# A change to a kernel

A Trainium2 kernel in raw Bass. Each change is traced through the code before it is run; then its result is given, and at the end why.

## The inputs

From the reference program:

~~~python
kernel_name = 'mk_xattn_ffn_d4_seqx_r8_0f51ea'
~~~

The reference program's inputs, by name, type and shape:

~~~text
x: float32 [32, 64, 128]
ctx_1024: float32 [32, 64, 128]
mask_BxS2_bf1: bool [32, 64]
mask_BxSxS2_bk0: bool [32, 64, 64]
L0_xattn_Wq: float32 [128, 128]
L0_xattn_bq: float32 [128]
L0_xattn_Wk: float32 [128, 128]
L0_xattn_bk: float32 [128]
L0_xattn_Wv: float32 [128, 128]
L0_xattn_bv: float32 [128]
L0_xattn_Wo: float32 [128, 128]
L0_xattn_bo: float32 [128]
L0_ffn_w1: float32 [128, 512]
L0_ffn_b1: float32 [512]
L0_ffn_w2: float32 [512, 128]
L0_ffn_b2: float32 [128]
L1_xattn_ln_gamma: float32 [128]
L1_xattn_ln_beta: float32 [128]
L1_xattn_w_q: float32 [128, 1024]
L1_xattn_w_kv: float32 [128, 2048]
L1_xattn_w_out: float32 [1024, 128]
L1_xattn_b_out: float32 [128]
L1_xattn_gate: float32 [1]
L1_ffn_router_w: float32 [128, 14]
L1_ffn_router_b: float32 [14]
L1_ffn_shared_w1: float32 [2, 128, 128]
L1_ffn_shared_b1: float32 [2, 128]
L1_ffn_shared_w2: float32 [2, 128, 128]
L1_ffn_shared_b2: float32 [2, 128]
L1_ffn_routed_w1: float32 [14, 128, 128]
L1_ffn_routed_b1: float32 [14, 128]
L1_ffn_routed_w2: float32 [14, 128, 128]
L1_ffn_routed_b2: float32 [14, 128]
L2_xattn_Wg: float32 [128, 8]
L2_xattn_bg: float32 [8]
L2_xattn_W1: float32 [8, 128, 512]
L2_xattn_b1: float32 [8, 512]
L2_xattn_W2: float32 [8, 512, 128]
L2_xattn_b2: float32 [8, 128]
L2_ffn_w_router: float32 [8, 128]
L2_ffn_w_gate: float32 [8, 352, 128]
L2_ffn_w_up: float32 [8, 352, 128]
L2_ffn_w_down: float32 [8, 128, 352]
L3_xattn_Wq: float32 [128, 128]
L3_xattn_Wk: float32 [128, 128]
L3_xattn_Wv: float32 [128, 128]
L3_xattn_Wo: float32 [128, 128]
L3_ffn_w_gate: float32 [384, 128]
L3_ffn_w_up: float32 [384, 128]
L3_ffn_w_down: float32 [128, 384]
~~~

## The kernel

This version passes the check below. Parts that the changes do not touch are left out, as marked.

~~~python
from contextlib import ExitStack
import concourse.bass as bass
from concourse import mybir
ALU = mybir.AluOpType
ACT = mybir.ActivationFunctionType
F32 = mybir.dt.float32
F32R = mybir.dt.float32r
U8 = mybir.dt.uint8
U32, I32 = mybir.dt.uint32, mybir.dt.int32
AX = mybir.AxisListType.X
P = 128
B, S, D = 32, 64, 128
TOK = B * S
NT = TOK // P
GT = 4
NG = NT // GT
GW = GT * P
H = 16
HP = H // 2
TILE = P
NTILE = 2 * TOK // TILE + 7
NB = NTILE + 1
CH = 8
NCH = 2 * NT // CH
# ... lines 25 to 43 left out
        self.tensor = self.vector = self.scalar = self.gpsimd = self.sync = None
        self.done = None
def tile_of(x, t):
    return x[:, bass.ds(t, 1), :].rearrange("p a d -> p (a d)")
def columns(x, t, n):
# ... lines 49 to 54 stand in the diff
    def __call__(self, n):
        return self.sem, self.base + n
CONTINUED = {"routed_hidden_in_psum": "hidden_in_psum", "routed_hidden": "h_ready", "routed_y_in_psum": "y_in_psum",
             "routed_weights_high": "w_high_ready", "routed_weights_split": "w_split", "routed_combined": "combined",
             "routed_rows_turned": "xnT_in_psum", "routed_rows_split": "xnT_ready", "routed_y": "on_ready",
# ... lines 60 to 63 left out
class Shared:
    def __init__(self, nc, ctx):
        self.nc, self.ctx, self.counted = nc, ctx, {}
    def sb(self, name, shape, dt=F32):
        return self.ctx.enter_context(self.nc.sbuf_tensor(name, shape, dt))
# ... lines 69 to 72 left out
    def counted_semaphore(self, name, total):
        if not total:
            return Signal(None, 0)
        name = CONTINUED.get(name, name)
        sem, base = self.counted.get(name) or (self.sem(name), 0)
        self.counted[name] = (sem, base + total)
        return Signal(sem, base)
class Norm:
    def __init__(self, sh, sb, tag, m, kind="norm"):
        self.st, self.mv = sb(f"{tag}_stats", [P, 2, 6]), sb(f"{tag}_meanvar", [P, 2, 2])
# ... lines 83 to 85 left out
        self.rstd_ready = sh.counted_semaphore(f"{kind}_rstd_ready", NT)
        self.nhalf, self.passed = m.nhalf, m.passed
    def stats(self, dve, x, t, p):
        if past(t, 2):
            dve.wait_ge(*self.rstd_ready(t - 1))
        dve.bn_stats(self.st[:, p, :], x).then_inc(self.stats_chain.sem, 1)
        dve.wait_ge(*self.stats_chain(2 * t + 1))
        apart(dve, self)
        dve.bn_aggr(self.mv[:, p, :], self.st[:, p, :]).then_inc(self.stats_chain.sem, 1)
        dve.wait_ge(*self.stats_chain(2 * t + 2))
        dve.tensor_scalar(self.ve[:, p, :], self.mv[:, p, 1:2], EPS, None, ALU.add).then_inc(self.var_ready.sem, 1)
    def rstd(self, pool, t, p, applied):
# ... lines 98 to 100 left out
        pool.tensor_tensor(self.rs[:, p, :], self.ve[:, p, :], self.nhalf[:, :], ALU.pow).then_inc(self.rstd_ready.sem, 1)
    def apply(self, dve, out, x, t, p):
        dve.wait_ge(*self.rstd_ready(t + 1))
        return dve.tensor_scalar(out, x, self.mv[:, p, 0:1], self.rs[:, p, 0:1], ALU.subtract, ALU.mult)
class NormAll:
    def __init__(self, sh, m, split):
# ... lines 107 to 109 left out
        self.rstd_ready = sh.counted_semaphore("all_rstd_ready", NG)
        self.xn_ready = sh.counted_semaphore("all_xn_ready", NG)
        self.xnT_ps = sh.counted_semaphore("all_xnT_in_psum", NG)
        self.xnT_ready = sh.counted_semaphore("all_xnT_ready", NG)
# ... lines 114 to 117 left out
    def tile_stats(self, dve, t):
        out = self.m.stats[:, bass.ds(t, 1), :].rearrange("p o s -> p (o s)")
        dve.bn_stats(out, tile_of(self.m.X, t)).then_inc(self.seen.sem, 1)
    def stats(self, dve, g, seen=False):
        m = self.m
        ts = slice(g * GT, (g + 1) * GT)
# ... lines 124 to 127 left out
    def aggregate(self, dve, g):
        m = self.m
        ts = slice(g * GT, (g + 1) * GT)
        dve.wait_ge(*self.seen(g * GT + GT))
        for t in range(g * GT, (g + 1) * GT):
            dve.bn_aggr(m.meanvar[:, t, :], m.stats[:, t, :]).then_inc(self.aggregated.sem, 1)
        dve.wait_ge(*self.aggregated(g * GT + GT))
        dve.tensor_scalar(m.vareps[:, ts], m.meanvar[:, ts, 1], EPS, None, ALU.add).then_inc(self.var_ready.sem, 1)
    def rstd(self, pool, g):
        m = self.m
        ts = slice(g * GT, (g + 1) * GT)
        pool.wait_ge(*self.var_ready(g + 1))
        pool.tensor_tensor(m.rstd[:, ts], m.vareps[:, ts], m.nhalf[:, :].broadcast_to([P, GT]),
                           ALU.pow).then_inc(self.rstd_ready.sem, 1)
    def apply(self, dve, g):
        m = self.m
        dve.wait_ge(*self.rstd_ready(g + 1))
        for i in range(GT):
# ... lines 146 to 151 stand in the diff
        if g:
            pe.wait_ge(*self.xnT_ready(g))
        for i in range(GT):
            tr = pe.transpose(self.bank[:, i * P:(i + 1) * P], self.m.xn[:, g * GT + i, :], self.m.ident[:, :])
        tr.then_inc(self.xnT_ps.sem, 1)
    def evacuate(self, act, g):
        act.wait_ge(*self.xnT_ps(g + 1))
        cols = slice(g * GW, (g + 1) * GW)
        if self.split:
            act.activation(self.split[0][:, cols], self.bank, ACT.Copy)
        act.activation(self.m.XNT[:, cols], self.bank, ACT.Copy).then_inc(self.xnT_ready.sem, 1)
    def low_part(self, pool, g):
        pool.wait_ge(*self.xnT_ready(g + 1))
        cols = slice(g * GW, (g + 1) * GW)
        hi, lo = self.split
        pool.tensor_tensor(lo[:, cols], self.m.XNT[:, cols], hi[:, cols], ALU.subtract).then_inc(self.split_ready.sem, 1)
def small_head_attention(sh, m, tag, start, w, bias):
    nc = sh.nc
    dh = D // H
    scale = float(dh) ** -0.5
    L = Layer()
    with ExitStack() as scope:
        def sb(name, shape, dt=F32):
            return scope.enter_context(nc.sbuf_tensor(f"{tag}_{name}", shape, dt))
        norm = Norm(sh, sb, f"{tag}_ln", m)
        xn = sb("xn", [P, 2, P])
# ... lines 178 to 189 left out
    J0, J1 = m.banks[0], m.banks[1]
    pS, pP, pO, J2 = m.wide[0], m.wide[1], m.banks[6], m.banks[7]
    sv = pS.rearrange("p a (h k) -> p (a h) k", k=S)
    signal = sh.counted_semaphore
    vones = signal("vones_set", 5)
    xn_ready, xnT_ready, xnT_ps = signal("xn_ready", NT), signal("xnT_ready", NT), signal("xnT_in_psum", NT)
    L.norm = norm
    q_ps, q_ready = signal("q_in_psum", NT), signal("q_ready", NT)
    k_ps, k_ready, kexp_ready = signal("k_in_psum", NT), signal("k_ready", NT), signal("kexp_ready", NT)
# ... lines 199 to 207 left out
    def tensor(pe):
        m.begin(pe, start)
        pe.wait_ge(*m.weights0)
        def turn_x(t, p):
            pe.wait_ge(*xn_ready(t + 1))
            if past(t, 1):
                pe.wait_ge(*q_ready(t))
            else:
                pe.wait_ge(*k_ready(1))
            pe.transpose(J0[:, 0:P], xn[:, p, :], m.ident[:, :]).then_inc(xnT_ps.sem, 1)
# ... lines 218 to 229 left out
        def keys(t, p):
            if past(t, 1):
                pe.wait_ge(*xnT_ready(t))
            pe.matmul(J0[:, 0:P], w["k"], columns(m.ctxT, t, P), start=True, stop=True).then_inc(k_ps.sem, 1)
# ... lines 234 to 252 left out
        def turn_out(t, p):
# ... lines 254 to 256 left out
            pe.transpose(J2[:, 0:P], on[:, p, :], m.ident[:, :]).then_inc(oT_ps.sem, 1)
        def queries(t, p, last=False):
            pe.wait_ge(*xnT_ready(t + 1))
            if not last:
                pe.wait_ge(*k_ready(t + 2))
            pe.matmul(J0[:, 0:P], w["q"], xnT[:, p, :], start=True, stop=True).then_inc(q_ps.sem, 1)
# ... lines 263 to 297 left out
    def scalar(act):
        m.begin(act, start)
        def evac(dst, src, ready, n, done, bias=None):
            act.wait_ge(*ready(n))
            if bias is None:
                act.activation(dst, src, ACT.Copy).then_inc(done.sem, 1)
            else:
                act.activation(dst, src, ACT.Identity, bias=bias).then_inc(done.sem, 1)
        def values(t, p):
# ... lines 307 to 311 left out
            for u in range(2):
                rows = slice(u * S, (u + 1) * S)
                act.activation(vbd[rows, p, :, u::2, 0:dh], J1[rows, 0:P].rearrange("p (b c d) -> p b c d", b=2, d=dh),
                               ACT.Copy).then_inc(v_ready.sem, 1)
        def step(n, p):
            q = 1 - p
            if live(n - 1):
                t = n - 1
                if past(t, 2):
                    act.wait_ge(*q_ps(t - 1))
# ... lines 322 to 344 left out
            if live(n - 2):
                act.wait_ge(*sub_ready(n - 1))
                pr = prob[:, p].rearrange("p h k -> p (h k)")
                act.activation(pr, pr, ACT.Exp, scale=scale).then_inc(prob_ready.sem, 1)
# ... lines 349 to 351 left out
    def gpsimd(pool):
# ... lines 353 to 359 left out
        def step(n, p):
            if live(n + 1):
                norm.rstd(pool, n + 1, 1 - p, xn_ready)
            if live(n):
                t = n
                pool.wait_ge(*k_ready(t + 1))
# ... lines 366 to 375 left out
                pool.tensor_copy(ctx1[:, p, :], columns(m.ctxT, t, P)).then_inc(ctx1_ready.sem, 1)
                if bias["o"] is not None:
                    if isinstance(t, int) and t == 0:
                        pool.wait_ge(*m.weights0)
                    pool.wait_ge(*xn_ready(t + 1))
                    xt = tile_of(m.X, t)
                    pool.tensor_tensor(xt, xt, bias["o"], ALU.add).then_inc(x_plus_bias.sem, 1)
        norm.rstd(pool, 0, 0, xn_ready)
        pipeline(pool, step, LO, HI, END)
    def vector(dve):
        m.begin(dve, start)
        def step(n, p):
# ... lines 388 to 418 left out
            if live(n):
                if past(n, 2):
                    dve.wait_ge(*xnT_ps(n - 1))
                norm.apply(dve, xn[:, p, :], tile_of(m.X, n), n, p).then_inc(xn_ready.sem, 1)
# ... lines 423 to 430 left out
class AheadOfAttention:
    def __init__(self, sh, m, w, store):
# ... lines 433 to 435 left out
        self.k_ps, self.k_ready = sh.counted_semaphore("k_in_psum", NG), sh.counted_semaphore("k_ready", NG)
# ... lines 437 to 443 left out
    def keep_keys(self, act):
        for g in range(NG):
            act.wait_ge(*self.k_ps(g + 1))
            act.activation(self.kT[:, g * GW:(g + 1) * GW], self.m.banks[2 + g], ACT.Copy).then_inc(self.k_ready.sem, 1)
# ... lines 448 to 462 left out
    def keep_values(self, act):
        for g in range(NG):
            act.wait_ge(*self.v_ps(g + 1))
            act.activation(self.v[:, g * GT:(g + 1) * GT, :, :].rearrange("p t b f -> p (t b f)"), self.m.banks[6 + g % 2],
                           ACT.Copy).then_inc(self.v_ready.sem, 1)
def prepared_attention(sh, m, tag, masks, w, ahead):
    nc = sh.nc
    dh = D // H
    scale = float(dh) ** -0.5
    L = Layer()
    with ExitStack() as scope:
        def sb(name, shape, dt=F32):
            return scope.enter_context(nc.sbuf_tensor(f"{tag}_{name}", shape, dt))
# ... lines 476 to 484 left out
    norm = NormAll(sh, m, None)
    norm.bank = m.banks[5]
    L.norm = norm
    pS, pP, pO, J2 = (m.pair0, m.wide[0]), m.wide[1], m.banks[6], m.banks[7]
    free = m.all_written["E3"]
    signal = sh.counted_semaphore
    vones = signal("vones_set", 5)
    q_ps, q_all = signal("q_in_psum", NG), signal("q_ready", NG)
# ... lines 493 to 500 left out
    def tensor(pe):
        pe.wait_ge(*free)
        pe.wait_ge(*masks)
        def queries(g):
            norm.turn(pe, g)
            pe.wait_ge(*norm.xnT_ready(g + 1))
            if g >= 2:
                pe.wait_ge(*q_all(g - 1))
            pe.matmul(m.banks[6 + g % 2], w["q"], m.XNT[:, g * GW:(g + 1) * GW], start=True, stop=True
                      ).then_inc(q_ps.sem, 1)
        def scores(t, p):
# ... lines 512 to 520 left out
            for b in range(2):
                for u in range(2):
                    rows = slice(u * S, (u + 1) * S)
# ... lines 524 to 527 left out
        def turn_out(t, p):
# ... lines 529 to 531 left out
            pe.transpose(J2[:, 0:P], on[:, p, :], m.ident[:, :]).then_inc(oT_ps.sem, 1)
# ... lines 533 to 548 left out
        def turn_probs(t, p):
# ... lines 550 to 552 left out
            for c in range(HP):
                tr = pe.transpose(pP[:, c // 4, c % 4 * P:c % 4 * P + P],
                                  prob[:, p, 2 * c:2 * c + 2, :].rearrange("p h k -> p (h k)"), m.ident[:, :])
                if c % 4 == 3:
                    tr.then_inc(probT_ps.sem, 1)
        def step(n, p):
# ... lines 559 to 561 left out
            if live(n - 3):
                turn_out(n - 3, q)
            if live(n - 2):
                weigh_values(n - 2, p)
            if live(n - 3):
# ... lines 567 to 573 stand in the diff
        scores(1, 1)
        queries(3)
# ... lines 576 to 586 stand in the diff
            for u in range(2):
                rows = slice(u * S, (u + 1) * S)
                act.activation(vbd[rows, p, :, u::2, 0:dh],
                               ahead.v[rows, bass.ds(t, 1), :, :].rearrange("p o b (c d) -> p (o b) c d", d=dh),
                               ACT.Copy).then_inc(vbd_ready.sem, 1)
        def exps(t, p):
            act.wait_ge(*sub_ready(t + 1))
            pr = prob[:, p].rearrange("p h k -> p (h k)")
            act.activation(pr, pr, ACT.Exp, scale=scale).then_inc(prob_ready.sem, 1)
        def step(n, p):
            q = 1 - p
            if live(n - 3):
                t = n - 3
                act.wait_ge(*oT_ps(t + 1))
                if past(t, 2):
                    act.wait_ge(*out_ps(t - 1))
                act.activation(oT[:, q, :], J2[:, 0:P], ACT.Copy).then_inc(oT_ready.sem, 1)
            if live(n - 1):
                values(n - 1, q)
            if live(n - 1):
                t = n - 1
                if past(t, 2):
                    act.wait_ge(*o_ps(t - 1))
                for half in range(2):
                    act.wait_ge(*probT_ps(2 * t + half + 1))
                    act.activation(probT[:, q, 4 * half:4 * half + 4, :].rearrange("p c q -> p (c q)"), pP[:, half, :],
# ... lines 613 to 623 stand in the diff
        pool.memset(vbd[:, :, :, :, :].rearrange("p a b h d -> p (a b h d)"), 0.0).then_inc(vones.sem, 1)
        for u in range(2):
            for a in range(2):
                pool.wait_ge(*vones(1 + 2 * u + a))
                pool.memset(vbd[u * S:(u + 1) * S, a, :, u::2, dh:dh + 1], 1.0).then_inc(vones.sem, 1)
        pool.wait_ge(*vones(5))
        pool.wait_ge(*ahead.k_ready(NG))
        def spread_keys(t, p):
            if past(t, 2):
                pool.wait_ge(*scores_ready(t - 1))
            for b in range(2):
                kk = ahead.kT[:, bass.ds(t * P + b * S, S)].rearrange("p (o k) -> p o k", o=1)
# ... lines 636 to 639 left out
        def queries(t, p):
            pool.wait_ge(*q_all(t // GT + 1 if isinstance(t, int) and t < LO else NG))
            pool.tensor_copy(qT[:, p, :], columns(m.XNT, t, P)).then_inc(qT_ready.sem, 1)
        def step(n, p):
            if live(n):
                spread_keys(n, p)
                queries(n, p)
        for t in range(2):
            spread_keys(t, t)
        for g in range(3):
            norm.rstd(pool, g)
        for t in range(2):
            queries(t, t)
        norm.rstd(pool, 3)
        pipeline(pool, step, LO, HI, NT, 2)
        for g in range(NG - 1):
# ... lines 656 to 661 stand in the diff
        def step(n, p):
            q = 1 - p
            if live(n - 4):
                t = n - 4
                dve.wait_ge(*out_ps(t + 1))
                xt = tile_of(m.X, t)
# ... lines 668 to 682 left out
            if live(n - 5):
                dve.wait_ge(*x_done(n - 4))
                after.tile_stats(dve, n - 5)
            if isinstance(n, int) and n >= NT:
                for g in {NT: (0, 1), NT + 1: (2,)}.get(n, ()):
                    after.aggregate(dve, g)
# ... lines 689 to 701 left out
def wide_head_attention(sh, m, tag, start, w):
    nc = sh.nc
    dh = 64
    scale = float(dh) ** -0.5
    L = Layer()
    with ExitStack() as scope:
        def sb(name, shape, dt=F32):
            return scope.enter_context(nc.sbuf_tensor(f"{tag}_{name}", shape, dt))
# ... lines 710 to 712 left out
        xn = sb("xn", [P, 2, P])
# ... lines 714 to 726 left out
    J0, J1 = m.banks[0], m.banks[1]
# ... lines 728 to 734 left out
    signal = sh.counted_semaphore
    x1_ready, xn_ready, xnT_ready, xnT_ps = signal("x1_ready", NT), signal("xn_ready", NT), signal("xnT_ready", NT), signal("xnT_in_psum", NT)
    q_ps, q_ready = signal("q_in_psum", 2 * NT), signal("q_ready", 2 * NT)
    k_ps, k_ready = signal("k_in_psum", 2 * NT), signal("k_ready", 2 * NT)
# ... lines 739 to 750 left out
    def tensor(pe):
# ... lines 752 to 762 left out
        def values(t, p):
            pe.wait_ge(*ctx1_ready(t + 1))
            wv = w["v"].rearrange("p (c u d) -> p c u d", u=2, d=dh)
            for b in range(2):
                if before_end(t, 2):
                    pe.wait_ge(*k_ready(2 * t + b + 5))
# ... lines 769 to 776 left out
        def turn_x(t, p):
            pe.wait_ge(*xn_ready(t + 1))
            if past(t, 2):
                pe.wait_ge(*v_ready(2 * t - 2))
            else:
                pe.wait_ge(*k_ready(2 * t + 2))
            pe.transpose(J0[:, 0:P], xn[:, p, :], m.ident[:, :]).then_inc(xnT_ps.sem, 1)
        def queries(t, p):
            pe.wait_ge(*xnT_ready(t + 1))
            for j in range(2):
                if j == 0:
                    if past(t, 2):
                        pe.wait_ge(*v_ready(2 * t - 3))
                    else:
                        pe.wait_ge(*k_ready(2 * t + 1))
                for c in range(4):
                    cc = 4 * j + c
                    mm = pe.matmul((J1, J0)[j][:, c * P:(c + 1) * P], w["q"][:, cc * P:(cc + 1) * P], xnT[:, p, :],
                                   start=True, stop=True)
                mm.then_inc(q_ps.sem, 1)
        def scores(t, p):
            pe.wait_ge(*q_ready(2 * t + 2))
            pe.wait_ge(*k_ready(2 * t + 2))
# ... lines 800 to 874 left out
    def scalar(act):
        m.begin(act, start)
        def step(n, p):
            q = 1 - p
            if live(n - 1):
                t = n - 1
                act.wait_ge(*xnT_ps(t + 1))
                if past(t, 2):
                    act.wait_ge(*q_ps(2 * t - 2))
                act.activation(xnT[:, q, :], J0[:, 0:P], ACT.Identity, bias=w["beta"],
                               scale=w["gamma"]).then_inc(xnT_ready.sem, 1)
            if live(n - 3):
# ... lines 887 to 889 left out
                for half in range(2):
                    act.wait_ge(*probT_ps(2 * t + half + 1))
                    act.activation(probT[:, q, 4 * half:4 * half + 4, :].rearrange("p c q -> p (c q)"),
                                   pP[:, half, :], ACT.Copy).then_inc(probT_ready.sem, 1)
            if live(n - 1):
# ... lines 895 to 897 left out
                for j in range(2):
                    act.wait_ge(*q_ps(2 * t + j + 1))
                    act.activation(qT[:, q, 4 * j:4 * j + 4, :].rearrange("p c q -> p (c q)"), (J1, J0)[j],
                                   ACT.Copy).then_inc(q_ready.sem, 1)
            if live(n - 4):
# ... lines 903 to 905 left out
                for j in range(2):
                    act.wait_ge(*oT_ps(2 * t + j + 1))
                    act.activation(oT[:, p, 4 * j:4 * j + 4, :].rearrange("p c q -> p (c q)"), pP[:, j, :],
                                   ACT.Copy).then_inc(oT_ready.sem, 1)
            if live(n):
# ... lines 911 to 913 left out
                for j in range(2):
                    act.wait_ge(*k_ps(2 * t + j + 1))
                    act.activation(kT[:, p, 4 * j:4 * j + 4].rearrange("p c b k -> p (c b k)"), (J1, J0)[j],
                                   ACT.Copy).then_inc(k_ready.sem, 1)
            if live(n - 2):
                act.wait_ge(*sub_ready(n - 1))
                pr = prob[:, p].rearrange("p h k -> p (h k)")
                act.activation(pr, pr, ACT.Exp, scale=scale).then_inc(prob_ready.sem, 1)
# ... lines 922 to 924 left out
    def gpsimd(pool):
        m.begin(pool, start)
        def context(t, p):
            if past(t, 2):
                pool.wait_ge(*v_ps(2 * t - 2))
            pool.tensor_copy(ctx1[:, p, :], columns(m.ctxT, t, P)).then_inc(ctx1_ready.sem, 1)
# ... lines 931 to 945 left out
    def vector(dve):
        m.begin(dve, start)
        def step(n, p):
            q = 1 - p
            if live(n):
                outer.apply(dve, x1[:, p, :], tile_of(m.X, n), n, p).then_inc(x1_ready.sem, 1)
# ... lines 952 to 985 left out
                dve.scalar_tensor_tensor(out=xt, in0=tmp[:, p, :], scalar=w["gate"], in1=xt, op0=ALU.mult,
                                         op1=ALU.add).then_inc(x_done.sem, 1)
# ... lines 988 to 1011 left out
def experts(sh, m, tag, start, spec):
    nc = sh.nc
    E, C, gated, router, ER = spec["E"], spec["C"], spec.get("gated"), spec.get("router"), spec.get("ER", 0)
# ... lines 1015 to 1020 left out
        def sb(name, shape, dt=F32):
            return scope.enter_context(nc.sbuf_tensor(f"{tag}_{name}", shape, dt))
# ... lines 1023 to 1038 left out
    J0, J1 = m.banks[0], m.banks[1]
    norm = NormAll(sh, m, (XH, XL))
    xn, XNT, xn_ready, xnT_ready = m.xn, m.XNT, norm.xn_ready, norm.xnT_ready
    begun, after, beside = spec.get("begun", 0), spec.get("then_norm"), spec.get("beside")
    ring = m.banks[2:6]
    pair = [m.banks[2:4], m.banks[4:6], [J0, J1]]
    Y = [m.banks[6], m.banks[7]]
    signal = sh.counted_semaphore
# ... lines 1047 to 1058 left out
    a_ps, s_ready, h_ready, y_ps, combined = (signal("hidden_in_psum", units * C), signal("silu_ready", units * C if gated else 0), signal("h_ready", units * C),
                                              signal("y_in_psum", units), signal("combined", units))
    L.done = combined(units)
    L.norm = norm
# ... lines 1063 to 1132 left out
    def residual(pool, g):
        pool.wait_ge(*xn_ready(g + 1))
        xg, ng = (x[:, g * GT:(g + 1) * GT, :] for x in (m.X, xn))
# ... lines 1136 to 1143 left out
    norm.route = None
    norm.residual = residual
# ... lines 1146 to 1255 left out
    def scalar(act):
# ... lines 1257 to 1274 left out
        def one(e, p):
            if not gated:
                act.wait_ge(*w_loaded[p](loads(e, p)))
            def first(g):
                u = NG * e + g
                for c in range(C):
# ... lines 1281 to 1287 left out
                    else:
# ... lines 1289 to 1291 left out
                        act.activation(h[:, g % 2, c, :], ring[(C * g + c) % 4], spec["func"],
                                       bias=spec["b1"][:, bass.ds(e * C + c, 1)]).then_inc(h_ready.sem, 1)
# ... lines 1294 to 1351 left out
    def vector(dve):
# ... lines 1353 to 1372 left out
        dve.wait_ge(*xn_ready(NG))
# ... lines 1374 to 1411 left out
        if not router:
            dve.wait_ge(*xn_ready(NG))
# ... lines 1414 to 1420 left out
        def one(e, p):
# ... lines 1422 to 1433 left out
            def second(e, p, g):
# ... lines 1435 to 1439 left out
                if has(e, 1):
                    dve.wait_ge(*combined(u - NG + 1))
                if not router:
                    xg = m.X[:, g * GT:(g + 1) * GT, :].rearrange("p t d -> p (t d)")
                    dve.tensor_tensor(xg, xg, y_bank(e, g), ALU.add).then_inc(combined.sem, 1)
                    return
                for i in range(GT):
                    t = g * GT + i
                    st = dve.scalar_tensor_tensor(out=m.X[:, t, :], in0=y_bank(e, g)[:, i * P:(i + 1) * P],
                                                  scalar=gates[:, t, bass.ds(e, 1)], in1=m.X[:, t, :],
                                                  op0=ALU.mult, op1=ALU.add)
                st.then_inc(combined.sem, 1)
            def next_norm(g):
                dve.wait_ge(*combined(NG * e + g + 1))
# ... lines 1454 to 1464 left out
        def middle():
            if router and spec.get("b2"):
                dve.wait_ge(*combined(NG * (E - 2) - 1))
                for g in range(NG):
                    dve.wait_ge(*b2_ps(g + 1))
                    xg = m.X[:, g * GT:(g + 1) * GT, :].rearrange("p t d -> p (t d)")
                    dve.tensor_tensor(xg, xg, J1[:, :], ALU.add).then_inc(b2_added.sem, 1)
# ... lines 1472 to 1475 left out
class Dispatch:
    def __init__(self, sh, m, tag, E, like=None):
        self.m, self.E = m, E
        signal = sh.counted_semaphore
# ... lines 1480 to 1510 left out
        self.exp_in, self.exp_out, self.gate_ready = signal("route_exp_in", 1), signal("route_exp_out", 1), signal("route_gate_ready", 1)
# ... lines 1512 to 1551 left out
    def gate_exps(self, act):
        act.wait_ge(*self.exp_in(1))
        act.activation(self.gate[:, 1, :], self.gate[:, 1, :], ACT.Exp).then_inc(self.exp_out.sem, 1)
    def gates(self, dve):
# ... lines 1556 to 1558 left out
        dve.tensor_tensor(self.gate[:, 1, :], self.gate[:, 1, :], self.gate[:, 0, :], ALU.mult
                          ).then_inc(self.gate_ready.sem, 1)
# ... lines 1561 to 1597 left out
    def places(self, dve, j):
        m, p = self.m, j % 2
        ks = slice(j * CH, (j + 1) * CH)
# ... lines 1601 to 1616 left out
    def table_products(self, pe, bank, j):
        p = j % 2
        pe.wait_ge(*self.ab_ready(j + 1))
        for k in range(CH):
            mm = pe.matmul(bank[:, 0:NB], self.Bm[:, p, k, :], self.A[:, p, k, :], start=j == 0 and k == 0,
                           stop=j == NCH - 1 and k == CH - 1, skip_group_check=True)
        mm.then_inc(self.ab_used.sem, 1)
    def table(self, act, bank):
        act.wait_ge(*self.ab_used(NCH))
        act.activation(self.owner[:, :], bank[:, 0:NB], ACT.Copy).then_inc(self.owner_ready.sem, 1)
# ... lines 1627 to 1637 left out
class NormRows(NormAll):
    def __init__(self, sh, m):
        self.seen = sh.counted_semaphore("all_stats", NT)
        self.aggregated = sh.counted_semaphore("all_aggregated", NT)
        self.var_ready = sh.counted_semaphore("all_var_ready", NG)
# ... lines 1643 to 1648 stand in the diff
    def __init__(self, sh, sb, E, C):
        self.first, self.last = sb("E3_first", [P, E, 2 * C * P]), sb("E3_last", [P, E, C, D])
        self.E, self.C = E, C
        self.zeroed = sh.counted_semaphore("E3_raw_zeroed", 1)
        self.raw_here = [sh.counted_semaphore(f"routed_raw_here{k}", 80 * (E // 2)) for k in range(2)]
        self.in_psum, self.ready = sh.counted_semaphore("routed_w_turned_in_psum", 3 * E), sh.counted_semaphore("routed_w_turned", 3 * E)
    def begin(self, raw, src, bank, ident):
        self.raw, self.src, self.bank, self.ident = raw, src, bank, ident
# ... lines 1657 to 1670 left out
    def turn(self, pe, q):
# ... lines 1672 to 1675 left out
        for c in range(self.C):
            tr = pe.transpose(self.bank[:, c * P:(c + 1) * P], self.raw[:, e % 2, k, c * P:(c + 1) * P], self.ident)
        tr.then_inc(self.in_psum.sem, 1)
    def keep(self, act, q):
# ... lines 1680 to 1683 left out
        act.activation(dst, self.bank[:, 0:n], ACT.Copy).then_inc(self.ready.sem, 1)
def dispatched_experts(sh, m, tag, start, spec):
    nc = sh.nc
    E, C, gated, disp = spec["E"], spec["C"], spec.get("gated"), spec["dispatch"]
    W1, W2, back, turns = spec["w1"], spec["w2"], spec["back"], spec.get("turns")
    L = Layer()
    with ExitStack() as scope:
        def sb(name, shape, dt=F32):
            return scope.enter_context(nc.sbuf_tensor(f"{tag}_{name}", shape, dt))
        xg, XT = sb("rows", [P, 4, D]), sb("XT", [P, 2, TILE])
# ... lines 1694 to 1697 left out
        if turns:
            turns.begin(sb("raw", [P, 2, 3, 3 * P]), spec["turn_from"], m.banks[5], m.ident[:, :])
    norm = NormAll(sh, m, None) if gated else NormRows(sh, m)
    xn_ready = norm.xn_ready
    T, Y, J1 = m.banks[0:2], m.banks[6:8], m.banks[1]
    rows, yrows = m.rows_dram, m.y_dram
    signal = sh.counted_semaphore
# ... lines 1705 to 1707 left out
    x_here = [signal(f"routed_rows_here{k}", 16 * uses(4, k)) for k in range(4)]
    xT_ps, xT_ready = signal("routed_rows_turned", NTILE), signal("routed_rows_split", NTILE)
    a_ps, h_ready, s_ready = signal("routed_hidden_in_psum", (2 if gated else 1) * NTILE), signal("routed_hidden", NTILE), signal("routed_silu", NTILE if gated else 0)
    w_ready = signal("routed_weights_ready", NTILE)
# ... lines 1712 to 1717 stand in the diff
    L.norm = norm
    m.split_free, m.weights_here = [], []
    def turned_at(n):
        return n - 2 if turns and 0 <= n - 2 < 3 * turns.E else None
    def sync(sp):
        for g in range(NG):
            sp.wait_ge(*xn_ready(g + 1))
            sp.dma_start(rows[g * GW:(g + 1) * GW, :].rearrange("(t p) d -> p t d", p=P),
                         m.xn[:, g * GT:(g + 1) * GT, :]).then_inc(rows_stored.sem, 16)
# ... lines 1727 to 1732 left out
        for g in range(NG):
            for k in range(2):
                at = k * TOK + g * GW
                sp.dma_start(back[:, k, g * GT:(g + 1) * GT, :],
                             yrows[at:at + GW, :].rearrange("(t p) d -> p t d", p=P)).then_inc(y_here[g].sem, 16)
    def tensor(pe):
        if spec.get("late"):
# ... lines 1740 to 1753 stand in the diff
        pe.wait_ge(*spec["weights_here"])
        def turn(i):
            pe.wait_ge(*x_here[i % 4](16 * (i // 4 + 1)))
            if i >= 2:
                pe.wait_ge(*xT_ready(i - 1))
            pe.transpose(T[i % 2][:, 0:P], xg[:, i % 4, :], m.ident[:, :]).then_inc(xT_ps.sem, 1)
# ... lines 1760 to 1777 left out
        def second(i):
            p = i % 2
            e = pe.value_load(disp.expert[0:1, i:i + 1], min_val=0, max_val=E - 1)
            pe.wait_ge(*h_ready(i + 1))
            if i >= 2:
                pe.wait_ge(*y_out(i - 1))
            for c in range(C):
                mm = pe.matmul(Y[p][:, 0:P], h[:, p, c, :],
# ... lines 1786 to 1791 stand in the diff
            if i + 1 < NTILE:
                turn(i + 1)
            if i >= 1:
                second(i - 1)
# ... lines 1796 to 1808 stand in the diff
        act.wait_ge(*disp.expert_ready(1))
        def rows_turned(i):
            act.wait_ge(*xT_ps(i + 1))
            if i >= 2:
                act.wait_ge(*a_ps(2 * i - 2))
            act.activation(XT[:, i % 2, :], T[i % 2][:, 0:P], ACT.Copy).then_inc(xT_ready.sem, 1)
        def weights(i):
            e = act.value_load(disp.expert[0:1, i:i + 1], min_val=0, max_val=E - 1)
            if i >= 2:
                act.wait_ge(*a_ps(2 * i - 2))
            act.activation(WE[:, i % 2, :], W1[:, bass.ds(e, 1), :].rearrange("p o f -> p (o f)"), ACT.Copy).then_inc(w_ready.sem, 1)
# ... lines 1820 to 1826 left out
        def hidden(i):
            p = i % 2
            e = act.value_load(disp.expert[0:1, i:i + 1], min_val=0, max_val=E - 1)
# ... lines 1830 to 1832 left out
            for c in range(C):
                ac = act.activation(h[:, p, c, :], m.banks[2 + i % 3][:, c * P:(c + 1) * P], spec["func"],
                                    bias=spec["b1"][:, bass.ds(e * C + c, 1)])
            ac.then_inc(h_ready.sem, 1)
        if gated:
# ... lines 1838 to 1844 left out
                if i + 1 < NTILE:
                    rows_turned(i + 1)
            disp.gate_exps(act)
        else:
            for i in range(NTILE):
# ... lines 1850 to 1855 stand in the diff
        if gated:
            for j in range(NCH):
                disp.owners(pool, j)
        m.begin(pool, start)
        if turns:
            turns.zero(pool)
        pool.wait_ge(*disp.token_ready(1))
        pool.wait_ge(*rows_stored(16 * NG))
        def fetch(i):
            if i >= 4:
                pool.wait_ge(*xT_ps(i - 3))
            pool.indirect_dma_start(out=xg[:, i % 4, :], out_offset=None, in_=rows[:, :],
                                    in_offset=bass.IndirectOffsetOnAxis(ap=disp.token_of[:, i:i + 1], axis=0)
                                    ).then_inc(x_here[i % 4].sem, 16)
        def send(i):
            pool.wait_ge(*y_out(i + 1))
            if i == 0:
                pool.wait_ge(*disp.place_ready(1))
            pool.indirect_dma_start(out=yrows[:, :], in_=y[:, i % 3, :], in_offset=None,
                                    out_offset=bass.IndirectOffsetOnAxis(ap=disp.place_of[:, i:i + 1], axis=0)
                                    ).then_inc(y_sent[i % 3].sem, 16)
        for i in range(3):
            fetch(i)
        for i in range(NTILE + 2):
            if i + 3 < NTILE:
                fetch(i + 3)
# ... lines 1882 to 1887 stand in the diff
            disp.slots(dve, J1)
            for j in range(NCH):
                disp.places(dve, j)
            disp.experts_of_tiles(dve)
            disp.indices(dve)
        m.begin(dve, start)
        dve.wait_ge(*disp.expert_ready(1))
# ... lines 1895 to 1899 left out
        def weights(i):
            e = dve.value_load(disp.expert[0:1, i:i + 1], min_val=0, max_val=E - 1)
# ... lines 1902 to 1913 left out
        def output(i):
            if not gated:
                e = dve.value_load(disp.expert[0:1, i:i + 1], min_val=0, max_val=E - 1)
# ... lines 1917 to 1938 left out
                spec["prepare"](dve, i - 4)
        output(NTILE - 1)
        disp.gates(dve)
        dve.wait_ge(*disp.gate_ready(1))
# ... lines 1943 to 1961 stand in the diff
    nc = sh.nc
    C = 3
    K = C * NG
    QMAX = 32767.0
    L = Layer()
    with ExitStack() as scope:
        def sb(name, shape, dt=F32):
            return scope.enter_context(nc.sbuf_tensor(f"{tag}_{name}", shape, dt))
        G, U, SG = (sb(name, [P, K, GW]) for name in ("gate", "up", "sig"))
        am = sb("amax", [P, 5, 2 * K])
        a1, b1 = sb("amax_rows", [P, 5]), sb("amax_all", [P, 5])
        scale, inv = sb("scale", [P, 5]), sb("inv", [P, 5])
        by_gated = sb("gated_scale_by_qmax", [P, 1])
    J0, J1 = m.banks[0], m.banks[1]
    norm = NormAll(sh, m, None)
    L.norm = norm
    xn, XNT, xn_ready, xnT_ready = m.xn, m.XNT, norm.xn_ready, norm.xnT_ready
    signal = sh.counted_semaphore
# ... lines 1980 to 2005 left out
    def tensor(pe):
# ... lines 2007 to 2010 left out
        def spread_max(r):
            pe.wait_ge(*rows_max(r + 1))
            pe.transpose(J0[0:1, 0:P], a1[:, r:r + 1], m.ident[:, :]).then_inc(turned.sem, 1)
            pe.wait_ge(*one_max(r + 1))
            pe.matmul(J1[:, 0:1], m.ones[0:1, :], b1[0:1, r:r + 1], start=True, stop=True).then_inc(spread_ps.sem, 1)
# ... lines 2016 to 2038 left out
    def scalar(act):
        m.begin(act, start)
        for g in range(NG):
            norm.evacuate(act, g)
        def gate_up(g):
            for j in range(2 * C):
                act.wait_ge(*gu_ps(2 * C * g + j + 1))
                apart(act, m)
                act.activation(piece((G, U)[j // C], C * g + j % C), m.banks[2 + j], ACT.Copy).then_inc(gu_here.sem, 1)
        with act.Fori(0, NG) as g:
            gate_up(g)
        def scaled(x, r, done):
            act.activation(x, x, ACT.Identity, bias=m.round[:, 0:1], scale=inv[:, r:r + 1]).then_inc(done.sem, 1)
        act.wait_ge(*inv_set(G_ + 1))
        act.wait_ge(*gu_here(2 * K))
        def gate_pass(n):
            if on(n):
                scaled(piece(G, n), G_, g_a)
            if on(n - 1):
                act.wait_ge(*g_q(n))
                apart(act, m)
                act.activation(piece(SG, n - 1), piece(G, n - 1), ACT.Sigmoid).then_inc(sig.sem, 1)
            if on(n - 2):
                act.wait_ge(*sig(n - 1))
                apart(act, m)
                act.activation(piece(SG, n - 2), piece(SG, n - 2), ACT.Identity, bias=m.round[:, 0:1],
                               scale=65536.0).then_inc(sig_a.sem, 1)
        passes(act, gate_pass, K, 2)
        act.wait_ge(*inv_set(S_ + 1))
        with act.Fori(0, K) as k:
            scaled(piece(G, k), S_, gs_a)
        act.wait_ge(*o_inv(1))
        with act.Fori(0, K) as k:
            scaled(piece(G, k), O_, o_a)
# ... lines 2073 to 2086 left out
    def vector(dve):
        m.begin(dve, start)
        norm.aggregate(dve, NG - 1)
        def greatest_x(g):
            dve.wait_ge(*xn_ready(g + 1))
# ... lines 2092 to 2097 left out
        def find_scale(r, src, seen, count, by=1.0 / QMAX):
# ... lines 2099 to 2103 left out
            dve.tensor_scalar(scale[:, r:r + 1], J1[:, 0:1], by, 1e-12, ALU.mult, ALU.max).then_inc(scale_set.sem, 1)
            dve.wait_ge(*scale_set(r + 1))
            dve.reciprocal(inv[:, r:r + 1], scale[:, r:r + 1]).then_inc(inv_set.sem, 1)
# ... lines 2107 to 2109 left out
        def quantise_x(n):
# ... lines 2111 to 2115 left out
            if not isinstance(n, int) or n >= 1:
                dve.wait_ge(*x_a(n))
                quantise(dve, columns(XNT, n - 1, GW), X_).then_inc(x_q.sem, 1)
# ... lines 2119 to 2149 left out
        dve.tensor_scalar(by_gated[:, :], scale[:, S_:S_ + 1], 1.0 / QMAX, None, ALU.mult).then_inc(by_gated_set.sem, 1)
# ... lines 2151 to 2165 left out
        dve.tensor_tensor(inv[:, O_:O_ + 1], inv[:, O_:O_ + 1], scale[:, S_:S_ + 1], ALU.mult).then_inc(o_inv.sem, 1)
# ... lines 2167 to 2169 left out
        for g in range(NG):
            dve.wait_ge(*y_ps(g + 1))
            xg = m.X[:, g * GT:(g + 1) * GT, :].rearrange("p t d -> p (t d)")
            dve.tensor_tensor(xg, xg, m.banks[2 + g % 2], ALU.add).then_inc(x_done.sem, 1)
    L.tensor, L.scalar, L.gpsimd, L.vector = tensor, scalar, gpsimd, vector
    return L
def late_preparation(sh, m, ins, load):
# ... lines 2177 to 2192 left out
    def vector(dve, n):
# ... lines 2194 to 2200 left out
        if n == 2:
            dve.tensor_scalar(m.hidden_keys[:, :, :], m.valid[:, :, :], -1.0, 1.0, ALU.mult, ALU.add).then_inc(mask_set, 1)
            dve.tensor_scalar(m.hidden_square[:, :], m.ident[:, :], NEG, None, ALU.mult).then_inc(mask_set, 1)
# ... lines 2204 to 2222 left out
    def tensor(pe):
        for k in range(4):
            tr = pe.transpose(m.banks[0][:, k * P:(k + 1) * P], w3_raw[:, k, :], m.ident[:, :])
        tr.then_inc(turned_ps, 1)
        pe.wait_ge(chain, 7)
        for k in range(3):
            if k >= 1:
                pe.wait_ge(turned, k)
            for c in range(C):
                tr = pe.transpose(m.banks[1 - k % 2][:, c * P:(c + 1) * P], q[:, k, c * P:(c + 1) * P], m.ident[:, :])
            tr.then_inc(turned_ps, 1)
        pe.wait_ge(turned, 4)
    def scalar(act):
        act.wait_ge(turned_ps, 1)
        act.activation(w3[:, :, :].rearrange("p k f -> p (k f)"), m.banks[0], ACT.Copy).then_inc(turned, 1)
        for k in range(3):
            act.wait_ge(turned_ps, k + 2)
            dst = d[:, :] if k == 2 else gu[:, k * C * P:(k + 1) * C * P]
            act.activation(dst, m.banks[1 - k % 2][:, 0:C * P], ACT.Copy).then_inc(turned, 1)
# ... lines 2242 to 2244 left out
def build(nc, ins, out, which=tuple(range(8))):
    ctx = ExitStack()
    with ctx:
        sh = Shared(nc, ctx)
        sb, sem = sh.sb, sh.sem
        class M:
            pass
        m = M()
        m.X = sb("X", [P, NT, D])
        m.ctxT = sb("ctxT", [P, TOK])
        m.xn = sb("xn", [P, NT, P])
# ... lines 2256 to 2261 stand in the diff
        hmask16 = sb("hmask16", [P, H])
        m.hidden_keys, m.hidden_square = sb("hidden_keys", [P, NT, S], F32R), sb("hidden_square", [P, P], F32R)
        m.rowvalid = sb("rowvalid", [P, NT])
        ctx_raw = m.xn
        psum = sh.ps("psum", [P, 8, 512])
        m.banks = [psum[:, i, :] for i in range(8)]
# ... lines 2268 to 2315 left out
        gate_raw, gate = spread("L1gate_raw", ins["L1_xattn_gate"]), sb("L1gate", [P, 1])
        w1["gate"] = gate[:, 0:1]
        gate_ready = sem("gate_ready")
# ... lines 2319 to 2353 left out
        late, qw, masks_set = late_preparation(sh, m, ins, load)
        NLOAD = 16 * len(loads)
# ... lines 2356 to 2379 left out
        m.norm_after, m.stats_after, m.all_written = {}, {}, {}
# ... lines 2381 to 2409 left out
        layers, st = [], start0
        if which[0] != 0:
# ... lines 2412 to 2414 left out
            st = st + [(loaded, NLOAD), (turned, NG + 2)]
        for k in which:
# ... lines 2417 to 2432 left out
            st = [layers[-1].done]
# ... lines 2434 to 2439 left out
        def _(sp):
            ctx_rows, x_rows = (ins[k].rearrange("(t u) s d -> (u s) t d", u=2) for k in ("ctx_1024", "x"))
            for g in range(NG):
                ts = slice(g * GT, (g + 1) * GT)
                sp.dma_start(ctx_raw[:, ts, :], ctx_rows[:, ts, :]).then_inc(ctx_loaded[g], 16)
            sp.dma_start(m.X[:, 0:GT, :], x_rows[:, 0:GT, :]).then_inc(x_first_loaded, 16)
            sp.dma_start(m.X[:, GT:NT, :], x_rows[:, GT:NT, :]).then_inc(x_loaded, 16)
# ... lines 2447 to 2454 left out
            for g in range(NG):
                ts = slice(g * GT, (g + 1) * GT)
                sp.wait_ge(final[0], final[1] - NG + 1 + g)
                sp.dma_start(out_rows[:, ts, :], m.X[:, ts, :]).then_inc(stored, 16)
            sp.wait_ge(stored, 16 * NG)
        @block.gpsimd
        def _(pool):
            pool.memset(m.ident[:, :], 0.0).then_inc(consts, 1)
# ... lines 2463 to 2503 left out
        def _(pe):
# ... lines 2505 to 2513 left out
            pe.transpose(m.banks[2][:, 0:3], rows0[:, :], m.ident[0:3, 0:3]).then_inc(turned_ps, 1)
# ... lines 2515 to 2518 left out
            pe.transpose(m.banks[2][:, 0:nrow], rows[0:nrow, :], m.ident[0:nrow, 0:nrow]).then_inc(turned_ps, 1)
            pe.wait_ge(rows_set, 1)
            pe.transpose(m.banks[3][:, 0:NT], rows_f[:, :], m.ident[0:NT, 0:NT]).then_inc(rows_ps, 1)
# ... lines 2522 to 2524 left out
        def _(act):
# ... lines 2526 to 2529 left out
            for g in range(NG):
                act.wait_ge(turned_ps, g + 1)
                act.activation(m.ctxT[:, g * GW:(g + 1) * GW], m.banks[g % 2], ACT.Copy).then_inc(turned, 1)
            act.wait_ge(turned_ps, NG + 1)
            act.activation(cols0[:, :], m.banks[2][:, 0:3], ACT.Copy).then_inc(turned, 1)
            layers[0].scalar(act)
            act.wait_ge(loaded, NLOAD)
            act.activation(gate[:, :], gate_raw, ACT.Tanh).then_inc(gate_ready, 1)
            act.wait_ge(turned_ps, NG + 2)
            act.activation(cols[:, 0:row[0]], m.banks[2][:, 0:row[0]], ACT.Copy).then_inc(turned, 1)
# ... lines 2540 to 2542 left out
        def _(dve):
# ... lines 2544 to 2561 left out
def kernel(**inputs):
# ... lines 2563 to 2567 left out
    for name in _INS:
        a = np.ascontiguousarray(inputs[name])
        arrays[f"in_{name}"] = a
        ins[name] = nc.dram_tensor(f"in_{name}", a.shape, mybir.dt.from_np(a.dtype), kind="ExternalInput").ap()
# ... lines 2572 to 2575 left out
~~~

## The check

Each version is built for the chip and then run in the instruction-level simulator with its race detector on. The run must end, and the outputs must be finite and agree with the reference within bounds. A version can fail by a data race, a semaphore race, a deadlock, NaN or inf, wrong values, a read of memory that it has not written, or a refusal by the build. The simulator fills memory that was never written with NaN and refuses most reads of bytes that still belong to an earlier tile.

## Change 1, to the kernel above

~~~diff
--- before.py
+++ after.py
@@ -49,6 +49,9 @@
     return x[:, bass.ds(t * n, n)]
 def apart(eng, m):
     eng.sem_inc(m.passed, 1)
+def idle_products(pe, m, n):
+    for _ in range(n):
+        pe.matmul(m.banks[4], m.ident[:, :], m.ctxT[:, 0:GW], start=True, stop=True)
 class Signal:
     def __init__(self, sem, base):
         self.sem, self.base = sem, base
@@ -146,6 +149,19 @@
             t = g * GT + i
             ap = dve.tensor_scalar(m.xn[:, t, :], m.X[:, t, :], m.meanvar[:, t, 0:1], m.rstd[:, t:t + 1],
                                    ALU.subtract, ALU.mult)
+        ap.then_inc(self.xn_ready.sem, 1)
+    def shift(self, dve, g, shifted):
+        m = self.m
+        ts = slice(g * GT, (g + 1) * GT)
+        dve.wait_ge(*self.rstd_ready(g + 1))
+        dve.scalar_tensor_tensor(out=m.shift[:, ts], in0=m.meanvar[:, ts, 0], scalar=-1.0, in1=m.rstd[:, ts],
+                                 op0=ALU.mult, op1=ALU.mult).then_inc(shifted.sem, 1)
+    def apply_shifted(self, act, g, shifted):
+        m = self.m
+        act.wait_ge(*shifted(g + 1))
+        for t in range(g * GT, (g + 1) * GT):
+            ap = act.activation(m.xn[:, t, :], m.X[:, t, :], ACT.Identity, bias=m.shift[:, t:t + 1],
+                                scale=m.rstd[:, t:t + 1])
         ap.then_inc(self.xn_ready.sem, 1)
     def turn(self, pe, g):
         pe.wait_ge(*self.xn_ready(g + 1))
@@ -567,7 +583,9 @@
                 project(n - 3, q)
             if live(n - 1):
                 turn_probs(n - 1, q)
+        idle_products(pe, m, 11)
         queries(0)
+        idle_products(pe, m, 1)
         queries(1)
         scores(0, 0)
         queries(2)
@@ -576,11 +594,12 @@
         pe.wait_ge(*q_all(NG))
         turn_probs(0, 0)
         pipeline(pe, step, LO, HI, END, 2)
+    def queries_kept(act, g):
+        norm.evacuate(act, g)
+        act.wait_ge(*q_ps(g + 1))
+        act.activation(m.XNT[:, g * GW:(g + 1) * GW], m.banks[6 + g % 2], ACT.Copy).then_inc(q_all.sem, 1)
+    norm.front, norm.group = lambda act: None, queries_kept
     def scalar(act):
-        def queries(g):
-            norm.evacuate(act, g)
-            act.wait_ge(*q_ps(g + 1))
-            act.activation(m.XNT[:, g * GW:(g + 1) * GW], m.banks[6 + g % 2], ACT.Copy).then_inc(q_all.sem, 1)
         def values(t, p):
             if past(t, 2):
                 act.wait_ge(*o_ps(t - 1))
@@ -613,11 +632,9 @@
                                    ACT.Copy).then_inc(probT_ready.sem, 1)
             if live(n):
                 exps(n, p)
-        for g in range(3):
-            queries(g)
         act.wait_ge(*vones(5))
         exps(0, 0)
-        queries(3)
+        queries_kept(act, 3)
         pipeline(act, step, LO, HI, END, 1)
     def gpsimd(pool):
         pool.wait_ge(*free)
@@ -656,6 +673,7 @@
             m.norm_after[tag].rstd(pool, g)
             m.norm_after[tag].apply(pool, g)
     def vector(dve):
+        dve.wait_ge(*norm.xn_ready(NG - 1))
         norm.apply(dve, NG - 1)
         dve.wait_ge(*masks)
         after = m.norm_after[tag]
@@ -1643,6 +1661,8 @@
         self.rstd_ready = sh.counted_semaphore("all_rstd_ready", NG)
         self.xn_ready = sh.counted_semaphore("all_xn_ready", NG)
         self.m, self.route = m, None
+    def evacuate(self, act, g):
+        pass
     def turn(self, pe, g):
         pass
 class TurnedWeights:
@@ -1712,6 +1732,7 @@
     y_ps, y_out = signal("routed_y_in_psum", NTILE), signal("routed_y", NTILE)
     y_sent = [signal(f"routed_y_sent{k}", 16 * uses(3, k)) for k in range(3)]
     y_here = [signal(f"routed_y_here{g}", 32) for g in range(NG)]
+    scaled, shifted = signal("routed_second_scaled", NG), signal("routed_shift", NG - 1)
     taken, combined = signal("routed_first_taken", NT), signal("routed_combined", NG)
     L.done = combined(NG)
     m.all_written[tag] = y_out(NTILE)
@@ -1740,14 +1761,19 @@
             spec["late"].tensor(pe)
         if gated:
             m.ahead.keys(pe)
+            pe.wait_ge(*m.ahead.k_ready(NG))
+            idle_products(pe, m, 6)
             for g in range(NG):
+                idle_products(pe, m, (0, 1, 1, 0)[g])
                 norm.turn(pe, g)
                 pe.wait_ge(*norm.xnT_ready(g + 1))
                 disp.logit_products(pe, J1, m.XNT, spec["wr"], g)
+            idle_products(pe, m, 5)
             disp.rank_products(pe, J1)
             m.ahead.values(pe)
-            for j in range(NCH):
-                disp.table_products(pe, J1, j)
+            disp.table_products(pe, J1, 0)
+            idle_products(pe, m, 4)
+            disp.table_products(pe, J1, 1)
             pe.wait_ge(*disp.owner_ready(1))
         m.begin(pe, start)
         pe.wait_ge(*disp.expert_ready(1))
@@ -1786,6 +1812,7 @@
                                W2[:, bass.ds(e, 1), c, :].rearrange("p o d -> p (o d)"),
                                start=c == 0, stop=c == C - 1)
             mm.then_inc(y_ps.sem, 1)
+        idle_products(pe, m, 6 if gated else 12)
         turn(0)
         for i in range(NTILE):
             first(i)
@@ -1796,13 +1823,30 @@
             if turned_at(i) is not None:
                 turns.turn(pe, turned_at(i))
         second(NTILE - 1)
+    def front(act):
+        spec["late"].scalar(act)
+        m.ahead.keep_keys(act)
+    norm.front, norm.group = front, norm.evacuate
+    def combine(act):
+        after = m.norm_after[tag]
+        def scale(g):
+            act.wait_ge(*y_here[g](32))
+            for t in range(g * GT, (g + 1) * GT):
+                ac = act.activation(back[:, 1, t, :], back[:, 1, t, :], ACT.Copy, scale=disp.gate[:, 1, t:t + 1])
+            ac.then_inc(scaled.sem, 1)
+        after.front(act)
+        act.wait_ge(*disp.gate_ready(1))
+        for g in range(3):
+            scale(g)
+        after.apply_shifted(act, 0, shifted)
+        scale(3)
+        after.group(act, 0)
+        for g in range(1, NG - 1):
+            after.apply_shifted(act, g, shifted)
+            after.group(act, g)
     def scalar(act):
-        if spec.get("late"):
-            spec["late"].scalar(act)
         if gated:
-            m.ahead.keep_keys(act)
-            for g in range(NG):
-                norm.evacuate(act, g)
+            norm.evacuate(act, NG - 1)
             m.ahead.keep_values(act)
             disp.table(act, J1)
         m.begin(act, start)
@@ -1850,6 +1894,7 @@
                 hidden(i)
                 if turned_at(i) is not None:
                     turns.keep(act, turned_at(i))
+        combine(act)
     def gpsimd(pool):
         for g in range(NG):
             norm.rstd(pool, g)
@@ -1882,6 +1927,8 @@
             if i >= 2:
                 send(i - 2)
     def vector(dve):
+        if gated:
+            dve.wait_ge(*norm.xn_ready(NG - 1))
         norm.apply(dve, NG - 1)
         if gated:
             disp.choose(dve, J1, None)
@@ -1943,19 +1990,17 @@
         after = m.norm_after[tag]
         for g in range(NG):
             dve.wait_ge(*y_here[g](32))
-            for k in range(2):
-                if k:
-                    dve.wait_ge(*taken(g * GT + GT))
-                for t in range(g * GT, (g + 1) * GT):
-                    st = dve.scalar_tensor_tensor(out=m.X[:, t, :], in0=back[:, k, t, :], scalar=disp.gate[:, k, t:t + 1],
-                                                  in1=m.X[:, t, :], op0=ALU.mult, op1=ALU.add)
-                    if k == 0:
-                        st.then_inc(taken.sem, 1)
-            st.then_inc(combined.sem, 1)
+            for t in range(g * GT, (g + 1) * GT):
+                dve.scalar_tensor_tensor(out=m.X[:, t, :], in0=back[:, 0, t, :], scalar=disp.gate[:, 0, t:t + 1],
+                                         in1=m.X[:, t, :], op0=ALU.mult, op1=ALU.add).then_inc(taken.sem, 1)
+            if g:
+                after.shift(dve, g - 1, shifted)
+            dve.wait_ge(*taken(g * GT + GT))
+            dve.wait_ge(*scaled(g + 1))
+            xg, yg = m.X[:, g * GT:(g + 1) * GT, :], back[:, 1, g * GT:(g + 1) * GT, :]
+            dve.tensor_tensor(xg, xg, yg, ALU.add).then_inc(combined.sem, 1)
             dve.wait_ge(*combined(g + 1))
             after.stats(dve, g)
-            if g:
-                after.apply(dve, g - 1)
     L.tensor, L.scalar, L.gpsimd, L.vector, L.sync = tensor, scalar, gpsimd, vector, sync
     return L
 def quantised_ffn(sh, m, tag, start, w):
@@ -2256,6 +2301,7 @@
         m.XNT = sb("XNT", [P, TOK])
         m.stats, m.meanvar = sb("stats", [P, NT, 6]), sb("meanvar", [P, NT, 2])
         m.vareps, m.rstd = sb("vareps", [P, NT]), sb("rstd", [P, NT])
+        m.shift = sb("norm_shift", [P, NT])
         m.ident = sb("ident", [P, P])
         m.nhalf = sb("nhalf", [P, 1])
         m.hmask = sb("hmask", [P, HP])
~~~

### Trace

1. Hunks in order.
- `idle_products`: n matmuls from `m.ident` and `m.ctxT[:, 0:GW]` into `m.banks[4]`, with no increment.
- `shift` (DVE writes `m.shift`) and `apply_shifted` (ACT writes `m.xn`, increments `xn_ready`).
- Prepared attention, PE: 11 idle products before `queries(0)`, 1 before `queries(1)`.
- `queries_kept` becomes `norm.group`; groups 0..2 leave this layer's ACT stream, 3 stays.
- Its DVE waits `xn_ready(NG - 1)` before `apply(NG - 1)`.
- `NormRows.evacuate` does nothing.
- New signals `scaled` (NG = 4) and `shifted` (3).
- Gated PE: a wait on `k_ready(NG)`, idle products, the table loop unrolled; 6 or 12 idle products before `turn(0)`.
- `front` and `combine` on ACT; late preparation, keys and evacuations 0..2 move there.
- Gated DVE waits `xn_ready(NG - 1)`.
- DVE combine: the k = 1 products go to ACT, one `tensor_tensor` adds; `apply` becomes `shift`.
- `m.shift` is [P, 16] fp32, 64 bytes per partition.

2. Which layers meet? `combine` calls `after.front` and `after.group` with `after = m.norm_after[tag]`. The non-gated layer uses `NormRows` and turns weights for E3; E3 is the gated one, and prepared attention waits on `all_written["E3"]`. So non-gated hands to E3 (`front`, `norm.evacuate`), and E3 hands to attention (the lambda, `queries_kept`). The attributes are set while the layers are formed, and the engine bodies are called later. `spec["late"]` without `.get` needs gated to carry it; the call site is left out, but the old ACT body ran late, then keys, then evacuations, which is the order `front` keeps.

3. Counts in the combine. DVE per group: four products, each incrementing `taken`, 16 = NT in all; group 0 waits for 4, group 2 for 12, group 3 for 16. ACT `scale(g)` increments `scaled` once per group, four in all; DVE waits 1..4. `shift` runs at g = 1, 2, 3 for groups 0, 1, 2, three increments against a total of NG - 1. `y_here[g](32)` is the full count of two DMAs of 16, and two engines may wait on it. The counts agree.

4. Can ACT and DVE lock? ACT: front, `gate_ready(1)`, scale 0, 1, 2, `apply_shifted(0)`, scale 3, group 0, and so on. `apply_shifted(0)` needs `shifted(1)`, which DVE gives in g = 1 before it waits `scaled(2)`. Before that it needs `scaled(1)`, already issued, and Pool's rstd 0. Scale 3 is needed only by DVE at g = 3, after `shift(2)`. `shifted(2)` comes in g = 2 and `shifted(3)` in g = 3; neither needs group 0 evacuated. Gates: for E3, `disp.gate_exps(act)` precedes `combine(act)`; DVE then runs `disp.gates`. No cycle.

5. PE against ACT in E3. PE: late tensor, keys, `k_ready(4)`, idle, then turn 0. ACT's front answers late and keys before anything that needs turn 0. Turn 0 waits `xn_ready(1)`, given by `apply_shifted(0)`; ACT group 0 waits `xnT_ps(1)`. Middle: turn 2 waits `xn_ready(3)` from `apply_shifted(2)`, after group 1. Last: turn 3 waits `xn_ready(4)` from DVE `apply(3)`, and ACT's remaining `evacuate(act, NG - 1)` waits for that. It proceeds.

6. E3 to attention. Pool waits `free`, fills vbd, spreads keys, does rstd 0..2, then `queries(0)` and `queries(1)`, both on `q_all(1)`, then rstd 3. rstd 2 needs DVE's third stats, hence `scaled(3)`, issued before ACT blocks. `q_all(1)` comes from `queries_kept(act, 0)`, which needs PE `queries(0)`. PE then has `queries(1)`, `scores(0, 0)` and `queries(2)`; ACT's group 2 waits `q_ps(3)`, behind `scores(0, 0)`, which can use qT of tile 0 after `q_all(1)`. `queries(2)` waits `q_all(1)`, fulfilled. `queries(3)` needs DVE `apply(3)`, which needs rstd 3, which Pool reaches after `q_all(1)`. It closes without a loop.

7. `xn_ready` now has ACT and DVE incrementing. Can a wait be met by the wrong one? `dve.wait_ge(*norm.xn_ready(NG - 1))` stands before group 3's apply in both layers, so DVE's increment is always the fourth. The non-gated DVE lacks this wait, but its predecessor is not a `combine` layer, so ACT does not feed that norm.

8. Memory of the ACT apply. Read of X: `shifted` follows `rstd_ready`, stats and `combined(g + 1)`, so group g is final. Later DVE writes of X follow `xn_ready(3)`. Write of `m.xn`: the old readers are the row-store DMAs, joined through `rows_stored`, Pool, sends and `y_here`; and PE transposes, joined through `xnT_ps`, on which ACT waited. `m.shift` is rewritten in E3 after DVE has waited for the previous layer's ACT applies.

9. `back[:, 1]` is scaled in place after `y_here[g](32)`; DVE touches only `back[:, 0]` until `scaled(g + 1)`. Gate column 1 is read after `gate_ready(1)`; a later dispatch rewriting it comes after DVE's `scaled(4)`. The next layer's DMA into `back` comes after that whole chain.

10. Arithmetic and operands. x·rstd + (−mean·rstd) equals the old form. The ScalarE page says an ACTIVATE takes scale and bias as immediates or per-partition pointers, which covers Copy with a [P, 1] scale. `tensor_tensor` has equal [P, 4, 128] operands in SBUF. DVE's X products are followed by `taken(g * GT + GT)` before the add reads them, as the Vector engine page demands for a read after write.

11. Bank 4, the odd one. N = 512 fp32 is exactly one bank. In E3, keys for group 2 sit in `m.banks[2 + g]` = bank 4; PE now waits `k_ready(NG)`, so ACT has read them. The table sum stays open in J1 (bank 1); per the PSUM page, `first_mm` clears only its own bank, so four idle products between j = 0 and j = 1 leave it intact. Flags still start at j = 0 and stop at j = 1. Before `turn(0)`, PE has passed `m.begin`; hidden uses bank 4 only afterwards, from the same queue. In attention, `free` = `y_out(NTILE)` implies the last hidden values were read. Bank 4 belongs to pP only if `wide[1]` is banks 4 and 5; turn_probs follows on PE anyway.

12. `ctxT` read by the idle products: written at the start by ACT, long ordered. Whether `AheadOfAttention`'s `store` overlays it is in left-out lines; nothing printed shows a later writer. The default `norm.bank` is likewise left out. Two more semaphores are taken; the total cannot be formed.

13. Weighing: no fault found. The riskiest access is idle bank 4 against ACT's key evacuation, closed by `pe.wait_ge(*m.ahead.k_ready(NG))`; next is the split `xn_ready`, closed by DVE's wait on `xn_ready(NG - 1)`. The remaining doubt lies in unseen aliases. The forecast is a pass.

Verdict before the run: it passes the check (chance of passing: 80 in 100).

### Result

The version deadlocked.

~~~text
DeadlockException: Deadlock detected!
simulate(): machine quiescent with 12 timeline(s) still parked — deadlock:
  The program has branches, so an instruction said to be still to come may never run.
  Core 0: ACT is stuck at I-11338 (Activation, kernel.py:1644): route_ab_used (Sem129) is 6 and must be >= 8. Everything found on this core that adds to it has run; PE I-6334 (Matmult, kernel.py:1639) is the last in program order.
  Core 0: SP is stuck at I-231 (EventSemaphore, just before kernel.py:1757): routed_y_sent0 (Sem215) is 208 and must be >= 416. PL I-1028 (DMACopy, kernel.py:1919) would add 16, but comes 15 instructions after I-1003, where PL is stuck; 12 more instructions would add to it.
  Core 0: PL is stuck at I-1003 (EventSemaphore, just before kernel.py:1912): route_token_ready (Sem131) is 1 and must be >= 2. DVE I-15901 
~~~

## Trying a fix

In the message ACT, at kernel.py:1644, needs `route_ab_used` at 8 and finds 6, while every increment found for it has run. That is `act.wait_ge(*self.ab_used(NCH))` in `table`. TOK = 2048 gives NT = 16, so with CH = 8, NCH = 2 * 16 // 8 = 4. Base 4, likely from the earlier dispatch, plus 4 is 8. The change replaced `for j in range(NCH)` by calls for j = 0 and j = 1, leaving 4 + 2 = 6. ACT therefore never produces the owner table; Pool's `route_token_ready` and SP's `routed_y_sent0` waits are likely downstream. DVE's entry is cut off. The repair must supply products 2 and 3, which also bring the sum's `stop` at j = NCH - 1. Lowering ACT's count would lose half of the table. The other printed literals, `range(3)` and `(0, 1, 1, 0)`, fit NG = 4.

~~~diff
--- before.py
+++ after.py
@@ -1774,5 +1774,6 @@
             disp.table_products(pe, J1, 0)
             idle_products(pe, m, 4)
-            disp.table_products(pe, J1, 1)
+            for j in range(1, NCH):
+                disp.table_products(pe, J1, j)
             pe.wait_ge(*disp.owner_ready(1))
         m.begin(pe, start)
~~~

PE again gives four increments, so `route_ab_used` reaches 4 + 4 = 8, and the sum in J1 opens at j = 0 and closes at j = 3. The four idle products stay after the first call and write bank 4 only. No semaphore or buffer is added. The risk is a second fault that the early stop hid, in E3's `combine` or the hand-over to prepared attention; the printed waits there appear to order everything, so a pass is likely. Chance of passing: 86 in 100.

The patched version passed the check.

The run confirms that with all four `table_products` calls issued the simulator finishes with correct outputs; the patched version was not run on a chip. The patch cures the fault, adds no order beyond that of the lost calls, and keeps the change, including the four idle products after the first chunk, whose placing no run tested alone. The base of 4 rests on left-out lines, as the try's "likely" says. The printed code shows no other place to mend.

## Why change 1 failed

A wait for at least a count is met only when the semaphore has reached that count; here PE adds one increment per chunk, in each call of `table_products`. Before the change, PE's `for j in range(NCH):` and ACT's `self.ab_used(NCH)` took their count from the same constant, so they could not drift apart.

A chip would hang too (not run): the code leaves the wait unsatisfiable, which the hang-debugging page of the Trainium skill lists among kernel-level causes.

The trace in hindsight. Step 11 went wrong. It says of the table products that "Flags still start at j = 0 and stop at j = 1". The printed line is `stop=j == NCH - 1 and k == CH - 1`, which puts the stop at j = 3. The trace treated the two written calls as if there were two chunks. Step 1 had recorded "the table loop unrolled" without noting a trip count.

Step 5, "PE against ACT in E3", ended at `evacuate(act, NG - 1)`, and no step followed ACT into `disp.table(act, J1)`. Setting its `self.ab_used(NCH)` beside the two remaining increments would have shown 2 against 4. The removed line `for j in range(NCH):` and the constants at the top were enough. Step 4's "No cycle" spoke of the new combine semaphores and holds for them. Step 13's "no fault found" and its forecast of a pass were false: they spoke for the whole change, and no step had counted `ab_used`.

Step 11's question whether idle products disturb the open sum was sound but beside the fault. The patched version keeps four of them inside that sum and passes.

To carry over. When a change writes out a loop as separate calls, work out the loop's bound from its constants and compare the number of calls with the count the consumer of their increments waits for.
